# A change to a kernel

A Trainium2 kernel in raw Bass. Each change is traced through the code before it is run; then its result is given, and at the end why.

## The inputs

The reference program's inputs, by name, type and shape:

~~~text
L0_attn_x: float32 [8, 512, 128]
L0_attn_P_q: float32 [16, 128, 64]
L0_attn_P_k: float32 [16, 128, 64]
L0_attn_P_v: float32 [16, 128, 64]
L0_attn_P_o: float32 [16, 128, 64]
L0_ffn_Wqkv: float32 [6, 128, 3072]
L0_ffn_q_scale: float32 [6, 64]
L0_ffn_k_scale: float32 [6, 64]
L0_ffn_Wo: float32 [6, 1024, 128]
L0_ffn_ln_g: float32 [6, 128]
L0_ffn_ln_b: float32 [6, 128]
L0_ffn_W1: float32 [6, 128, 682]
L0_ffn_b1: float32 [6, 682]
L0_ffn_W2: float32 [6, 341, 128]
L0_ffn_b2: float32 [6, 128]
~~~

## The kernel

This version passes the check below. Parts that the changes do not touch are left out, as marked.

~~~python
from contextlib import ExitStack
import numpy as np
import concourse.bass as bass
from concourse import mybir
F32 = mybir.dt.float32
F32R = mybir.dt.float32r
BF16 = mybir.dt.bfloat16
ALU = mybir.AluOpType
ACT = mybir.ActivationFunctionType
AX = mybir.AxisListType
NB = 8
T = 512
D = 128
P = 128
MT = T // P
H = 16
DH = 64
DEPTH = 6
WIN = 32
G = 4
HG = H // G
CQ = HG * DH
WP = T // (2 * WIN)
KW = 3 * WIN
XC = WIN + T
# ... lines 26 to 28 left out
STEPS = H
NEG = -1e30
LN_EPS = 1e-5
def ge(engine, sem, count):
    if isinstance(count, int) and count <= 0:
        return
    engine.wait_ge(sem, count)
# ... lines 36 to 40 left out
        self.group = b * G + c // HG
        self.g, self.m = self.pos // MT, self.pos % MT
        self.par, self.gpar = self.pos % 2, self.g % 2
def at(b, j, lag):
    c = j - lag
    if isinstance(b, int) and not 0 <= b * STEPS + c < NB * STEPS:
        return None
    return At(b, c)
# ... lines 49 to 58 left out
def tokens(X, batch):
    return X[:, batch * T:(batch + 1) * T] if isinstance(batch, int) else X[:, bass.ts(batch, T)]
F_XT, F_LOGITS, F_DIAGONAL, F_PROB = 14, 1, 2, 2
def first_attention(nc, dram, X, ident, banks):
    with ExitStack() as ctx:
        sb = lambda name, shape, dt=F32: ctx.enter_context(nc.sbuf_tensor("f_" + name, shape, dt))
        sem = lambda name: ctx.enter_context(nc.semaphore("f_" + name))
# ... lines 66 to 70 left out
        x_cur = sb("x_cur", [P, T])
        xh, xl = sb("xh", [P, 2, T], F32R), sb("xl", [P, 2, T], F32R)
        yh, yl = sb("yh", [P, 2, T], F32R), sb("yl", [P, 2, T], F32R)
        E = sb("E", [P, 2, MT, T])
        diag_only = sb("diag_only", [P, MT, P])
        ident_b, mask_b, mask_f = sb("ident_b", [P, P], BF16), sb("mask_b", [P, P], BF16), sb("mask_f", [P, P])
        negmax, esum = sb("negmax", [P, 2, MT]), sb("esum", [P, 4, MT])
        ediag, erec = sb("ediag", [P, 2, MT]), sb("erec", [P, 2, MT])
        prob, prob_all = sb("prob", [P, MT, H]), sb("prob_all", [P, MT, H])
        V = sb("V", [P, MT, H * DH])
        O = sb("O", [P, 2, T])
        OT = sb("OT", [P, 2, MT, P])
# ... lines 83 to 85 left out
        p_y, p_s, p_v, p_t, p_z = banks[0], banks[1:5], banks[5], banks[6], banks[7]
# ... lines 87 to 91 left out
        v_ready, v_out, o_ready, ot_ready, ot_out, z_ready = (sem(n) for n in ("v_ready", "v_out", "o_ready", "ot_ready", "ot_out", "z_ready"))
        sum_ready, stats_ready, aggr_ready, var_ready, rstd_ready, x_out = (sem(n) for n in ("sum_ready", "stats_ready", "aggr_ready", "var_ready", "rstd_ready", "x_out"))
        half_set = sem("half_set")
        with nc.Block() as block:
# ... lines 96 to 108 left out
            def _(pe):
                pe.wait_ge(loaded, 96)
                for q in range(4):
                    for h in range(4 * q, 4 * q + 4):
                        ins = pe.matmul(p_s[q][:, h % 4 * P:(h % 4 + 1) * P], pq_sb[:, h * D:(h + 1) * D],
                                        pk_sb[:, h * D:(h + 1) * D], start=True, stop=True)
                    ins.then_inc(m_made, 1)
                def transpose_x(b):
                    ge(pe, xc_ready, b * 16)
                    x = X if isinstance(b, int) and b == 0 else x_cur
                    for i in range(MT):
                        ins = pe.transpose(p_t[:, i * P:(i + 1) * P], x[:, i * P:(i + 1) * P], ident[:, :])
# ... lines 121 to 124 left out
                def step(b, j, odd):
                    a = at(b, j, 0)
                    def next_x():
# ... lines 128 to 131 left out
                    def logits():
                        s = at(b, j, F_LOGITS)
                        if s:
                            pe.wait_ge(yl_ready, s.k + 1)
                            for i in range(MT):
# ... lines 137 to 141 left out
                                pe.matmul(p_s[i][:, q], ident_b[:, :], mask_b[:, :], start=False, stop=True,
                                          skip_group_check=True).then_inc(logits_ready, 1)
                    def projected():
                        if a:
# ... lines 146 to 150 left out
                            pe.matmul(p_y[:, :], mh[:, a.pos, :], xl[:, odd, :], start=False, stop=True).then_inc(y_ready, 1)
                    def values():
                        if a and j >= 8:
                            i, half = divmod(j - 8, 2)
# ... lines 155 to 158 left out
                            pe.matmul(p_v[:, :], xh[:, odd, q], pvl[:, c], start=False, stop=True).then_inc(v_ready, 1)
                    def out_projection():
                        o = at(b, j, STEPS)
                        if o and 5 <= j < 13:
                            i, half = divmod(j - 5, 2)
# ... lines 164 to 166 left out
                            for c in range(4):
                                ins = pe.matmul(p_z[:, i * P:(i + 1) * P], OT[:, half, c, :], po_sb[:, 4 * half + c, :],
                                                start=(half + c == 0), stop=(half == 1 and c == 3))
                            ins.then_inc(z_ready, 1)
                    def transposes():
                        o = at(b, j, STEPS)
                        if o and 4 <= j < 12:
# ... lines 174 to 177 left out
                            for c in range(4):
                                ins = pe.transpose(p_t[:, c * P:(c + 1) * P], O[:, j % 2, c * P:(c + 1) * P], ident[:, :])
                            ins.then_inc(ot_ready, 1)
# ... lines 181 to 184 left out
            def _(act):
                act.wait_ge(loaded, 96)
                for q in range(4):
                    act.wait_ge(m_made, q + 1)
                    act.activation(mh[:, 4 * q:4 * q + 4, :], p_s[q][:, :].rearrange("p (a b) -> p a b", a=4),
                                   ACT.Copy, scale=8.0).then_inc(w_hi, 1)
                act.activation(pvh[:, :], pv_sb[:, :], ACT.Copy).then_inc(w_hi, 1)
                def high_x(b, odd):
                    act.wait_ge(xt_ready, b + 1)
                    act.activation(xh[:, odd, :], p_t[:, :], ACT.Copy).then_inc(xh_ready, 1)
                high_x(0, 0)
                def step(b, j, odd):
# ... lines 197 to 199 left out
                    def high_y():
                        if a:
                            act.wait_ge(y_ready, a.k + 1)
                            ge(act, logits_ready, (a.k - 1) * MT)
                            act.activation(yh[:, a.par, :], p_y[:, :], ACT.Copy).then_inc(yh_ready, 1)
                    def exps():
                        s = at(b, j, F_LOGITS)
                        if s:
                            for i in range(MT):
# ... lines 209 to 213 left out
                                act.activation(E[:, s.par, i, 0:w], p_s[i][:, 0:w], ACT.Exp, bias=negmax[:, s.par, i:i + 1],
                                               accum_out=esum[:, s.pos % 4, i:i + 1]).then_inc(exp_ready, 1)
                    def values():
                        if a and j >= 8:
                            i, half = divmod(j - 8, 2)
                            act.wait_ge(v_ready, b * 8 + j - 7)
                            ge(act, o_ready, (b - 1) * 8 + j - 7)
                            act.activation(V[:, i, half * T:half * T + T], p_v[:, :], ACT.Copy).then_inc(v_out, 1)
                    def transposed():
                        o = at(b, j, STEPS)
                        if o and 4 <= j < 12:
                            act.wait_ge(ot_ready, o.batch * 8 + j - 3)
                            ge(act, z_ready, o.batch * 8 + j - 5)
                            act.activation(OT[:, j % 2, :, :], p_t[:, :].rearrange("p (c t) -> p c t", c=4),
                                           ACT.Copy).then_inc(ot_out, 1)
# ... lines 229 to 232 left out
            def _(pool):
                pool.memset(mhalf[:, :], -0.5).then_inc(half_set, 1)
                pool.wait_ge(half_set, 1)
                def step(b, j, odd):
                    o = at(b, j, STEPS)
                    if o and 3 <= j < 11:
                        i, half = divmod(j - 3, 2)
                        pool.wait_ge(v_out, o.batch * 8 + j - 2)
                        pool.wait_ge(all_ready, o.batch + 1)
                        ge(pool, ot_ready, o.batch * 8 + j - 4)
                        heads = prob_all[:, i, 8 * half:8 * half + 8].unsqueeze(2).to_broadcast([P, 8, DH])
                        pool.tensor_tensor(O[:, half, :].rearrange("p (h f) -> p h f", f=DH),
                                           V[:, i, half * T:half * T + T].rearrange("p (h f) -> p h f", f=DH),
                                           heads, ALU.mult).then_inc(o_ready, 1)
# ... lines 247 to 251 left out
            def _(dve):
# ... lines 253 to 255 left out
                for q in range(4):
                    dve.wait_ge(w_hi, q + 1)
                    dve.scalar_tensor_tensor(ml[:, 4 * q:4 * q + 4, :].rearrange("p a b -> p (a b)"), p_s[q][:, :], 8.0,
                                             mh[:, 4 * q:4 * q + 4, :].rearrange("p a b -> p (a b)").bitcast(F32),
                                             ALU.mult, ALU.subtract).then_inc(w_lo, 1)
                dve.wait_ge(w_hi, 5)
                dve.tensor_tensor(pvl[:, :], pv_sb[:, :], pvh[:, :].bitcast(F32), ALU.subtract).then_inc(w_lo, 1)
                def low_x(b, odd):
                    dve.wait_ge(xh_ready, b + 1)
                    dve.tensor_tensor(xl[:, odd, :], p_t[:, :], xh[:, odd, :].bitcast(F32), ALU.subtract).then_inc(xl_ready, 1)
                low_x(0, 0)
                def step(b, j, odd):
# ... lines 268 to 275 left out
                    def diagonals():
                        g = at(b, j, F_DIAGONAL)
                        if g:
                            for i in range(MT):
# ... lines 280 to 283 left out
                                dve.scalar_tensor_tensor(diag_only[:, i, :], E[:, g.par, i, i * P:(i + 1) * P], 1.0, ident[:, :], ALU.mult,
                                                         ALU.mult, accum_out=ediag[:, g.par, i:i + 1]).then_inc(diag_ready, 1)
                    def maxima():
                        s = at(b, j, F_LOGITS)
                        if s:
                            for i in range(MT):
# ... lines 290 to 292 left out
                                dve.tensor_reduce(negmax[:, s.par, i:i + 1], p_s[i][:, 0:(i + 1) * P], AX.X, ALU.max,
                                                  negate=True).then_inc(max_ready, 1)
                    def probs():
                        r = at(b, j, F_PROB)
                        if r:
                            dve.reciprocal(erec[:, r.par, :], esum[:, r.pos % 4, :]).then_inc(rec_ready, 1)
                            dve.wait_ge(rec_ready, r.k + 1)
                            dve.wait_ge(diag_ready, (r.k + 1) * MT)
                            dve.tensor_tensor(prob[:, :, r.pos], ediag[:, r.par, :], erec[:, r.par, :],
                                              ALU.mult).then_inc(prob_ready, 1)
                            if r.pos == H - 1:
                                dve.wait_ge(prob_ready, r.k + 1)
                                ge(dve, o_ready, r.batch * 8)
                                dve.tensor_copy(prob_all[:, :, :], prob[:, :, :]).then_inc(all_ready, 1)
                    def norms():
                        o = at(b, j, STEPS)
                        if o and j == 13:
                            dve.wait_ge(z_ready, (o.batch + 1) * 8)
                            ge(dve, x_out, o.batch)
                            dve.tensor_tensor(xn[:, :], tokens(X, o.batch), p_z[:, :], ALU.add).then_inc(sum_ready, 1)
                            dve.wait_ge(sum_ready, o.batch + 1)
                            statistics(dve, xn, st, ag, ve, stats_ready, aggr_ready, var_ready, o.batch)
                        if o and j == 14:
                            normalise(dve, xn, ag, rstd, rstd_ready, tokens(X, o.batch), x_out, o.batch)
                    for stage in (diagonals, low_y, maxima, norms, probs):
                        stage()
                every_step(dve, step, STEPS)
def statistics(dve, x, st, ag, ve, stats_ready, aggr_ready, var_ready, n):
    for i in range(MT):
        ins = dve.bn_stats(st[:, i, :], x[:, i * D:(i + 1) * D])
    ins.then_inc(stats_ready, 1)
    dve.wait_ge(stats_ready, n + 1)
    dve.memset(ve[:, :], 0.0)
    for i in range(MT):
        ins = dve.bn_aggr(ag[:, i, :], st[:, i, :])
    ins.then_inc(aggr_ready, 1)
    dve.wait_ge(aggr_ready, n + 1)
    dve.tensor_scalar(ve[:, :], ag[:, :, 1], LN_EPS, None, ALU.add).then_inc(var_ready, 1)
def normalise(dve, x, ag, rstd, rstd_ready, out, done, n):
    dve.wait_ge(rstd_ready, n + 1)
    for i in range(MT):
        ins = dve.tensor_scalar(out[:, i * D:(i + 1) * D], x[:, i * D:(i + 1) * D], ag[:, i, 0:1], rstd[:, i:i + 1],
                                ALU.subtract, ALU.mult)
    ins.then_inc(done, 1)
class Weights:
    def __init__(self, nc, ctx):
        sb = lambda name, shape: ctx.enter_context(nc.sbuf_tensor(name, shape, F32))
        self.qkv = sb("w_qkv", [P, G, 3 * CQ])
        self.scales = sb("w_scales", [P, 2, DH])
        self.out = sb("w_out", [P, 8, D])
        self.w1 = sb("w_w1", [P, 2 * DI])
        self.w2 = sb("w_w2", [P, NF, D])
        self.cols = sb("w_cols", [P, 2 + 2 * NF])
        self.b2 = sb("w_b2", [P, D])
    def attention_loads(self, dram, layer):
        return ((self.qkv[:, :, :], dram["qkv"][layer]),
                (self.scales[:, :, :], dram["scales"][layer].partition_broadcast(P)))
    def feed_forward_loads(self, dram, layer):
# ... lines 351 to 357 stand in the diff
        made[name] = ctx.enter_context(nc.sbuf_tensor("a_" + name, shape, dt))
    for n in ("wh", "wl"):
        sb(n, [P, G, 3 * CQ], F32R)
    for n in ("tabs_c", "tabs_s", "rot_c", "rot_s"):
        sb(n, [P, MT, 2, DH])
    sb("masks_f", [P, 2, 4 * KW])
    sb("masks", [P, 2, 4 * KW], F32R)
    sb("ident_r", [P, P], F32R)
    sb("minus_half", [P, 2 * HG])
    sb("first_exp", [P, 1])
    sb("x_cur", [P, T])
    sb("xs", [P, T])
    for n in ("xh", "xl"):
        sb(n, [P, 2, XC], F32R)
# ... lines 372 to 382 stand in the diff
        sb(n, [P, 2, 4])
    sb("PT", [KW, 2, 4, P])
    sb("OT", [P, 2, 2, T])
    return made
def attention_constants(nc, dram, ctx, A, ident):
    sem = lambda name: ctx.enter_context(nc.semaphore("c_" + name))
    loaded, zeroed, made = sem("loaded"), sem("zeroed"), sem("made")
    with nc.Block() as block:
        @block.sync
        def _(sp):
            for dst, src in ((A["tabs_c"][:, :, :, :], "rot_cos"), (A["tabs_s"][:, :, :, :], "rot_sin"),
                             (A["masks_f"][:, :, :], "windows")):
                sp.dma_start(dst, dram[src]).then_inc(loaded, 16)
# ... lines 396 to 404 stand in the diff
                dve.memset(A[n][:, :, 0:WIN + 2].bitcast(F32), 0.0).then_inc(made, 1)
            dve.tensor_copy(A["ident_r"][:, :], ident[:, :]).then_inc(made, 1)
            dve.wait_ge(loaded, 48)
            dve.tensor_copy(A["masks"][:, :, :], A["masks_f"][:, :, :]).then_inc(made, 1)
            dve.wait_ge(made, 4)
def split_attention_weights(A, w, S, groups, act=None, dve=None):
    for g in range(*groups):
        if act:
            act.activation(A["wh"][:, g, :], w.qkv[:, g, :], ACT.Copy).then_inc(S["aw_hi"], 1)
        if dve:
            dve.wait_ge(S["aw_hi"], g + 1)
            dve.tensor_tensor(A["wl"][:, g, :], w.qkv[:, g, :], A["wh"][:, g, :].bitcast(F32), ALU.subtract)
    if dve and groups[1] == G:
        rot_c, rot_s, tabs_c, tabs_s = A["rot_c"], A["rot_s"], A["tabs_c"], A["tabs_s"]
        dve.tensor_tensor(rot_c[:, :, :, :].rearrange("p m s f -> p m (s f)"),
                          tabs_c[:, :, :, :].rearrange("p m s f -> p m (s f)"),
                          w.scales[:, :, :].rearrange("p s f -> p (s f)").unsqueeze(1).to_broadcast([P, MT, 2 * DH]),
                          ALU.mult)
        swap = lambda x: x.rearrange("p s (h f) -> p s h f", h=2)
        for m in range(MT):
            dve.tensor_tensor(swap(rot_s[:, m, :, :]), swap(tabs_s[:, m, :, :]), swap(w.scales[:, :, :])[:, :, ::-1, :],
                              ALU.mult)
# ... lines 427 to 447 stand in the diff
            def transpose_x(b):
                ge(pe, S["xc"], b * 16)
                x = X if isinstance(b, int) and b == 0 else x_cur
                for i in range(MT):
                    ins = pe.transpose(p_v[:, i * P:(i + 1) * P], x[:, i * P:(i + 1) * P], ident[:, :])
                ins.then_inc(S["xt"], 1)
            def step(b, j, odd):
                a = at(b, j, 0)
                def next_x():
                    if a and j == XT_STEP:
                        ge(pe, S["v_out"], a.k)
                        transpose_x(b + 1)
                def project():
                    if a:
# ... lines 462 to 468 stand in the diff
                        pe.matmul(p_qk[a.par][:, :], xh[:, odd, m], wl[:, g, 0:2 * CQ], start=False, stop=True).then_inc(S["qk"], 1)
                def values():
                    if a:
                        g = a.g
                        ge(pe, S["v_out"], a.k)
                        if j in (0, XT_STEP):
                            pe.wait_ge(S["xs"], b + 1 + (j > 0))
                        c = slice(2 * CQ, 3 * CQ)
                        for n in range(1 + (a.m == MT - 1)):
                            m = slice((a.m + n) * P, (a.m + n) * P + (WIN if n else P))
                            to = p_v[0:WIN if n else P, n * CQ:(n + 1) * CQ]
                            pe.matmul(to, xh[:, odd, m], wh[:, g, c], start=True, stop=False)
                            pe.matmul(to, xl[:, odd, m], wh[:, g, c], start=False, stop=False)
                            ins = pe.matmul(to, xh[:, odd, m], wl[:, g, c], start=False, stop=True)
                        ins.then_inc(S["v"], 1)
                def outputs():
                    o = at(b, j, LAG_O)
# ... lines 486 to 503 stand in the diff
                        for hp in range(2):
                            ins = pe.matmul(p_y[:, i * P:(i + 1) * P], OT[:, y.gpar, hp, i * P:(i + 1) * P],
                                            w.out[:, 2 * y.g + hp, :], start=(y.pos + hp == 0),
                                            stop=(y.g == G - 1 and hp == 1), skip_group_check=True)
                        ins.then_inc(S["y"], 1)
                def transpose_probs():
                    t = at(b, j, LAG_PT)
                    if t:
                        pe.wait_ge(S["pn"], t.k + 1)
                        ge(pe, S["pt_out"], t.k)
                        for n in range(4):
                            ins = pe.transpose(p_p[0:KW, n * P:(n + 1) * P], PN[:, t.par, n, :], ident[:, :])
                        ins.then_inc(S["pt"], 1)
                def transpose_qk():
# ... lines 518 to 541 stand in the diff
            transpose_x(0)
            every_step(pe, step, LAG_Y + 1)
        @block.scalar
        def _(act):
            def shift_x(b):
                act.wait_ge(S["xt"], b + 1)
                ge(act, S["xl"], b)
                act.activation(xs[0:64, :], p_v[0:64, :], ACT.Copy)
                act.activation(xs[64:P, 1:T], p_v[64:P, 0:T - 1], ACT.Copy).then_inc(S["xs"], 1)
            act.activation(A["first_exp"][:, :], minus_half[:, 0:1], ACT.Exp)
            act.wait_ge(S["x_pad"], 1)
            shift_x(0)
            def step(b, j, odd):
                a = at(b, j, 0)
                def next_x():
                    if a and j == XT_STEP:
                        shift_x(b + 1)
                def values():
                    v_ = at(b, j, 1)
# ... lines 561 to 573 stand in the diff
                        ge(act, S["summed"], a.k)
                        act.activation(sq[:, :], p_qk[a.par][:, :], ACT.Square).then_inc(S["sq"], 1)
                def exps():
                    s = at(b, j, LAG_E)
                    if s:
                        act.wait_ge(S["max"], s.k + 1)
                        ge(act, S["pn"], s.k - 1)
                        for n in range(4):
                            ins = act.activation(E[:, s.par, n, :], p_s[:, n * KW:(n + 1) * KW], ACT.Exp,
                                                 bias=negmax[:, s.par, n:n + 1], accum_out=esum[:, s.par, n:n + 1])
                        ins.then_inc(S["exp"], 1)
                def outputs():
                    o = at(b, j, LAG_O)
# ... lines 587 to 593 stand in the diff
                    t = at(b, j, LAG_PT)
                    if t:
                        act.wait_ge(S["pt"], t.k + 1)
# ... lines 597 to 629 stand in the diff
                    if s:
                        pool.wait_ge(S["rec"], s.k + 1)
                        ge(pool, S["pt"], s.k - 1)
# ... lines 633 to 639 stand in the diff
        def _(dve):
            def split_x(b, odd):
                dve.wait_ge(S["xs"], b + 1)
                dve.tensor_copy(xh[:, odd, WIN:XC], xs[:, :]).then_inc(S["xh"], 1)
                dve.wait_ge(S["xh"], b + 1)
                dve.tensor_tensor(xl[:, odd, WIN:XC], xs[:, :], xh[:, odd, WIN:XC].bitcast(F32),
                                  ALU.subtract).then_inc(S["xl"], 1)
            dve.memset(xs[:, 0:1], 0.0).then_inc(S["x_pad"], 1)
            split_x(0, 0)
            def step(b, j, odd):
                a = at(b, j, 0)
                def next_x():
                    if a and j == XT_STEP + 1:
                        split_x(b + 1, 1 - odd)
                def maxima():
                    s = at(b, j, LAG_E)
                    if s:
                        dve.wait_ge(S["logits"], s.k + 1)
# ... lines 658 to 690 stand in the diff
                        ge(dve, S["red"], a.k - 1)
                        dve.tensor_reduce(ssq[:, a.par, :], sq[:, :].rearrange("p (h f) -> p h f", f=DH), AX.X,
                                          ALU.add).then_inc(S["summed"], 1)
# ... lines 694 to 709 stand in the diff
                        dve.wait_ge(S["exp"], s.k + 1)
                        ge(dve, S["pn"], s.k - 1)
                        dve.reciprocal(erec[:, s.par, :], esum[:, s.par, :]).then_inc(S["rec"], 1)
                def residual():
                    y = at(b, j, LAG_Y)
# ... lines 715 to 725 stand in the diff
def clear(nc, sems):
    for s in sems:
        nc.sync.sem_clear(s)
    nc.all_engine_barrier()
def feed_forward(nc, dram, X, ident, banks, A, w, layer, S):
    with ExitStack() as ctx:
        sb = lambda name, shape, dt=F32: ctx.enter_context(nc.sbuf_tensor("d_" + name, shape, dt))
        w1h, w1l = sb("w1h", [P, 2 * DI], F32R), sb("w1l", [P, 2 * DI], F32R)
        minus_half = sb("minus_half", [P, MT])
        x_cur, y = A["x_cur"], A["sq"]
        xs, xn = A["v"][:, 0, :], A["r"][:, 0, :]
        st, ag = sb("st", [P, MT, 6]), sb("ag", [P, MT, 2])
        ve, rstd = sb("ve", [P, MT]), sb("rstd", [P, MT])
        xt, xh, xl = sb("xt", [P, T]), sb("xh", [P, T], F32R), sb("xl", [P, T], F32R)
        gate, h = sb("gate", [P, NF, T]), sb("h", [P, NF, T])
        p_x, p_n, p_h, p_y = banks[0], banks[1], banks[2:6], banks[7]
        p_r = banks[6]
        def every_batch(engine, step):
            for n in range(4):
                step(n)
            with engine.Fori(4, NB) as n:
                step(n)
            for n in range(NB, NB + 3):
                step(n)
        def run_stages(n, stages):
            for stage, lag in stages:
                if not isinstance(n, int) or 0 <= n - lag < NB:
                    stage(n - lag)
        with nc.Block() as block:
            @block.sync
            def _(sp):
                sp.dma_start(w.out[:, :, :], dram["wo"][layer]).then_inc(S["weights"], 16)
                with sp.Fori(1, NB) as b:
                    sp.wait_ge(S["xt"], b)
                    sp.dma_start(x_cur[:, :], tokens(X, b)).then_inc(S["xc"], 16)
                sp.wait_ge(S["weights"], 16)
            @block.tensor
            def _(pe):
                def transpose_x(b):
                    ge(pe, S["xc"], b * 16)
                    ge(pe, S["xs"], b)
                    x = X if isinstance(b, int) and b == 0 else x_cur
                    for i in range(MT):
                        ins = pe.transpose(p_x[:, i * P:(i + 1) * P], x[:, i * P:(i + 1) * P], ident[:, :])
                    ins.then_inc(S["xt"], 1)
                def back(b):
                    pe.wait_ge(S["xs"], b + 1)
                    ge(pe, S["normed"], b)
                    for i in range(MT):
                        ins = pe.transpose(p_n[:, i * P:(i + 1) * P], xs[:, i * P:(i + 1) * P], ident[:, :])
                    ins.then_inc(S["back"], 1)
                def again(b):
                    pe.wait_ge(S["normed"], b + 1)
                    ge(pe, S["affine"], b)
                    for i in range(MT):
                        ins = pe.transpose(p_r[:, i * P:(i + 1) * P], xn[:, i * P:(i + 1) * P], ident[:, :])
                    ins.then_inc(S["again"], 1)
                def up(b):
                    pe.wait_ge(S["xl"], b + 1)
                    if isinstance(b, int) and b == 0:
                        pe.wait_ge(S["w_lo"], 1)
                    for c, (o, n) in enumerate(FCH):
                        for part in range(2):
# ... lines 789 to 791 left out
                            col = slice(DI * (1 - part) + o, DI * (1 - part) + o + n)
                            pe.matmul(bank[0:n, :], w1h[:, col], xh[:, :], start=True, stop=False)
                            pe.matmul(bank[0:n, :], w1l[:, col], xh[:, :], start=False, stop=False)
                            pe.matmul(bank[0:n, :], w1h[:, col], xl[:, :], start=False, stop=True).then_inc(S["up"], 1)
                def down(b):
                    ge(pe, S["x_out"], b)
                    for c, (o, n) in enumerate(FCH):
                        pe.wait_ge(S["h"], b * NF + c + 1)
                        for i in range(MT):
                            ins = pe.matmul(p_y[:, i * P:(i + 1) * P], h[0:n, c, i * P:(i + 1) * P], w.w2[0:n, c, :],
                                            start=(c + i == 0), stop=(c == NF - 1), skip_group_check=True)
                    ins.then_inc(S["down"], 1)
# ... lines 804 to 807 left out
            def _(act):
                def shift(b):
                    act.wait_ge(S["xt"], b + 1)
                    ge(act, S["back"], b)
                    act.activation(xs[0:64, :], p_x[0:64, :], ACT.Copy)
                    act.activation(xs[64:P, 1:T], p_x[64:P, 0:T - 1], ACT.Copy).then_inc(S["xs"], 1)
# ... lines 814 to 827 left out
                act.activation(w1h[:, :], w.w1[:, :], ACT.Copy).then_inc(S["w_hi"], 1)
# ... lines 829 to 831 left out
            def _(pool):
                pool.memset(minus_half[:, :], -0.5).then_inc(S["const_made"], 1)
                pool.wait_ge(S["const_made"], 1)
                def power(b):
# ... lines 836 to 841 left out
            def _(dve):
                def products(b):
                    for c, (o, n) in enumerate(FCH):
# ... lines 845 to 847 left out
                        dve.scalar_tensor_tensor(h[0:n, c, :], p_h[2 * (c % 2) + 1][0:n, :],
                                                 w.cols[0:n, 3 + 2 * c:4 + 2 * c], gate[0:n, c, :], ALU.add,
                                                 ALU.mult).then_inc(S["h"], 1)
# ... lines 851 to 854 left out
                def split(b):
                    dve.wait_ge(S["affine"], b + 1)
                    ge(dve, S["up"], b * 2 * NF)
                    dve.tensor_copy(xh[:, :], xt[:, :]).then_inc(S["xh"], 1)
                    dve.wait_ge(S["xh"], b + 1)
                    dve.tensor_tensor(xl[:, :], xt[:, :], xh[:, :].bitcast(F32), ALU.subtract).then_inc(S["xl"], 1)
                def residual(b):
                    dve.wait_ge(S["down"], b + 1)
                    dve.tensor_tensor(y[:, :].rearrange("p (i d) -> p i d", d=D), p_y[:, :].rearrange("p (i d) -> p i d", d=D),
                                      w.b2[:, :].unsqueeze(1).to_broadcast([P, MT, D]), ALU.add).then_inc(S["x_out"], 1)
                    dve.wait_ge(S["x_out"], b + 1)
                    dve.tensor_tensor(tokens(X, b), tokens(X, b), y[:, :], ALU.add).then_inc(S["x_added"], 1)
# ... lines 867 to 873 left out
                dve.memset(xs[:, 0:1], 0.0).then_inc(S["pads"], 1)
# ... lines 875 to 879 left out
def last_norm(nc, X, X0, out):
    with ExitStack() as ctx:
        sb = lambda name, shape: ctx.enter_context(nc.sbuf_tensor("n_" + name, shape, F32))
        sem = lambda name: ctx.enter_context(nc.semaphore("n_" + name))
# ... lines 884 to 889 left out
        with nc.Block() as block:
            @block.vector
            def _(dve):
                for b in range(NB + 1):
                    if b < NB:
                        dve.wait_ge(x0_loaded, 16)
                        dve.tensor_tensor(X[:, b * T:(b + 1) * T], X[:, b * T:(b + 1) * T], x0[:, b, :],
                                          ALU.add).then_inc(sum_ready, 1)
# ... lines 898 to 909 left out
            def _(sp):
                sp.dma_start(x0[:, :, :], X0.rearrange("p (b t) -> p b t", b=NB)).then_inc(x0_loaded, 16)
                for b in range(NB):
                    sp.wait_ge(y_ready, b + 1)
                    sp.dma_start(out[:, b * MT:(b + 1) * MT, :], y[:, b, :].rearrange("p (n d) -> p n d", d=D)).then_inc(stored, 16)
                sp.wait_ge(stored, 16 * NB)
def build(nc, dram, out):
    with ExitStack() as ctx:
        X = ctx.enter_context(nc.sbuf_tensor("X", [P, NB * T], F32))
        ident = ctx.enter_context(nc.sbuf_tensor("ident", [P, P], F32))
        banks = [ctx.enter_context(nc.psum_tensor(f"bank{i}", [P, 512], F32)) for i in range(8)]
        X0 = nc.dram_tensor("x0_kept", (P, NB * T), F32).ap()
        ident_loaded = ctx.enter_context(nc.semaphore("ident_loaded"))
        with nc.Block() as block:
            @block.sync
            def _(sp):
                sp.dma_start(ident[:, :], dram["ident"]).then_inc(ident_loaded, 16)
                sp.wait_ge(ident_loaded, 16)
        first_attention(nc, dram, X, ident, banks)
        with ExitStack() as inner:
            w = Weights(nc, inner)
            A = attention_buffers(nc, inner)
            attention_constants(nc, dram, inner, A, ident)
            SA, sa = semaphores(nc, inner, "a_", ATTENTION_SEMS)
            SF, sf = semaphores(nc, inner, "d_", FEED_FORWARD_SEMS)
            kept = inner.enter_context(nc.semaphore("kept"))
            with nc.Block() as block:
                @block.sync
                def _(sp):
                    for dst, src in w.attention_loads(dram, DEPTH - 1) + ((w.out[:, :, :], dram["wo"][DEPTH - 1]),):
                        sp.dma_start(dst, src).then_inc(SF["weights"], 16)
                    sp.dma_start(X0, X[:, :]).then_inc(kept, 16)
                    sp.wait_ge(kept, 16)
                @block.scalar
                def _(act):
                    act.wait_ge(SF["weights"], 48)
                    split_attention_weights(A, w, SF, (0, G), act=act)
                @block.vector
                def _(dve):
                    dve.wait_ge(SF["weights"], 48)
# ... lines 950 to 957 left out
def tables():
# ... lines 959 to 963 left out
    half = np.arange(0, DH, 2, dtype=f)
# ... lines 965 to 971 left out
    both = lambda x: np.stack([x * scale * f(8.0), x * (f(1) / scale)], 1).reshape(MT, P, 2, DH).transpose(1, 0, 2, 3)
# ... lines 973 to 1008 left out
~~~

## The check

Each version is built for the chip and then run in the instruction-level simulator with its race detector on. The run must end, and the outputs must be finite and agree with the reference within bounds. A version can fail by a data race, a semaphore race, a deadlock, NaN or inf, wrong values, a read of memory that it has not written, or a refusal by the build. The simulator fills memory that was never written with NaN and refuses most reads of bytes that still belong to an earlier tile.

## Change 1, to the kernel above

~~~diff
--- before.py
+++ after.py
@@ -351,7 +351,7 @@
         return ((self.w1[:, :], dram["w1"][layer]), (self.w2[:, :, :], dram["w2"][layer]),
                 (self.cols[:, :], dram["cols"][layer]), (self.b2[:, :], dram["b2"][layer].partition_broadcast(P)))
 XT_STEP = 5
-LAG_R, LAG_A, LAG_T, LAG_S, LAG_E, LAG_PT, LAG_O, LAG_Y = 1, 2, 3, 7, 8, 10, 11, 15
+LAG_R, LAG_T, LAG_S, LAG_E, LAG_PT, LAG_O, LAG_Y = 1, 3, 5, 6, 8, 9, 11
 def attention_buffers(nc, ctx):
     made = {}
     def sb(name, shape, dt=F32):
@@ -372,11 +372,11 @@
     sb("sq", [P, 2 * CQ])
     for n in ("ssq", "ssqc", "rn"):
         sb(n, [P, 2, 2 * HG])
-    for n in ("qn", "u", "v", "r"):
+    for n in ("u", "v", "r"):
         sb(n, [P, 2, 2 * CQ])
-    sb("QT", [P, 2, 2, WP, P])
-    sb("KT", [P, 2, 2, XC])
-    sb("V", [KW, G, WP, CQ])
+    sb("QK", [P, 2, 4, XC])
+    for n in ("V_even", "V_odd"):
+        sb(n, [P, G, MT, CQ])
     sb("E", [P, 2, 4, KW])
     sb("PN", [P, 2, 4, KW])
     for n in ("negmax", "esum", "erec"):
@@ -396,9 +396,8 @@
         @block.gpsimd
         def _(pool):
             pool.memset(A["minus_half"][:, :], -0.5).then_inc(zeroed, 1)
-            pool.memset(A["QT"][:, :, :, :, :], 0.0).then_inc(zeroed, 1)
-            pool.memset(A["KT"][:, :, :, 0:WIN], 0.0).then_inc(zeroed, 1)
-            pool.wait_ge(zeroed, 3)
+            pool.memset(A["QK"][:, :, :, 0:WIN], 0.0).then_inc(zeroed, 1)
+            pool.wait_ge(zeroed, 2)
         @block.vector
         def _(dve):
             for n in ("xh", "xl"):
@@ -427,21 +426,33 @@
 def windowed_attention(nc, X, ident, banks, A, w, dram, layer, S):
     wh, wl, rot_c, rot_s, masks, ident_r, minus_half = (
         A[n] for n in ("wh", "wl", "rot_c", "rot_s", "masks", "ident_r", "minus_half"))
-    x_cur, xs, xh, xl, sq, ssq, ssqc, rn, qn, u, v, r = (
-        A[n] for n in ("x_cur", "xs", "xh", "xl", "sq", "ssq", "ssqc", "rn", "qn", "u", "v", "r"))
-    QT, KT, V, E, PN, negmax, esum, erec, PT, OT = (
-        A[n] for n in ("QT", "KT", "V", "E", "PN", "negmax", "esum", "erec", "PT", "OT"))
+    x_cur, xs, xh, xl, sq, ssq, ssqc, rn, u, v, r = (
+        A[n] for n in ("x_cur", "xs", "xh", "xl", "sq", "ssq", "ssqc", "rn", "u", "v", "r"))
+    QK, V_even, V_odd, E, PN, negmax, esum, erec, PT, OT = (
+        A[n] for n in ("QK", "V_even", "V_odd", "E", "PN", "negmax", "esum", "erec", "PT", "OT"))
     p_qk, p_v, p_t, p_s, p_p, p_o, p_y = banks[0:2], banks[2], banks[3], banks[4], banks[5], banks[6], banks[7]
     with nc.Block() as block:
         @block.sync
         def _(sp):
             for dst, src in w.feed_forward_loads(dram, layer) + w.attention_loads(dram, layer):
                 sp.dma_start(dst, src).then_inc(S["weights"], 16)
-            with sp.Fori(1, NB) as b:
-                sp.wait_ge(S["xt"], b)
-                sp.dma_start(x_cur[:, :], tokens(X, b)).then_inc(S["xc"], 16)
-            sp.wait_ge(S["xt"], NB)
-            sp.dma_start(x_cur[:, :], tokens(X, NB - 1)).then_inc(S["xc"], 16)
+            moved = [0, 0]
+            for b in range(NB):
+                for j in range(STEPS):
+                    a = at(b, j, 0)
+                    if j == 0:
+                        sp.wait_ge(S["xt"], b + 1)
+                        sp.dma_start(x_cur[:, :], tokens(X, min(b + 1, NB - 1))).then_inc(S["xc"], 16)
+                    done = S[f"v_moved{a.par}"]
+                    sp.wait_ge(S["v_out"], a.k + 1)
+                    ge(sp, done, moved[a.par])
+                    sp.dma_start(V_odd[0:64, a.g, a.m, :], V_even[64:P, a.g, a.m, :]).then_inc(done, 16)
+                    if a.m:
+                        sp.dma_start(V_odd[64:KW, a.g, a.m - 1, :], V_even[0:WIN, a.g, a.m, :]).then_inc(done, 16)
+                    moved[a.par] += 32 if a.m else 16
+            for i in range(2):
+                sp.wait_ge(S[f"v_moved{i}"], moved[i])
+            sp.wait_ge(S["xc"], 16 * NB)
             sp.wait_ge(S["weights"], 96)
         @block.tensor
         def _(pe):
@@ -462,7 +473,7 @@
                         if j == 0:
                             pe.wait_ge(S["xl"], b + 1)
                         ge(pe, S["sq"], a.k - 1)
-                        ge(pe, S["qn"], a.k - 1)
+                        ge(pe, S["v_rot"], a.k - 1)
                         m, g = slice(WIN + a.m * P, WIN + (a.m + 1) * P), a.g
                         pe.matmul(p_qk[a.par][:, :], xh[:, odd, m], wh[:, g, 0:2 * CQ], start=True, stop=False)
                         pe.matmul(p_qk[a.par][:, :], xl[:, odd, m], wh[:, g, 0:2 * CQ], start=False, stop=False)
@@ -486,18 +497,21 @@
                     if o:
                         pe.wait_ge(S["pt_out"], o.k + 1)
                         pe.wait_ge(S["v_out"], o.k - o.m + 4)
+                        pe.wait_ge(S["v_moved0"], (o.group + 1) * 48)
+                        pe.wait_ge(S["v_moved1"], (o.group + 1) * 64)
                         ge(pe, S["o_out"], o.k)
-                        hp, half = divmod(o.m, 2)
+                        half, hp = divmod(o.m, 2)
                         for n in range(4):
+                            V = (V_odd if n % 2 else V_even)[0:KW, o.g, 2 * half + n // 2, :]
                             for h in range(2):
                                 q, c = slice(64 * h, 64 * h + 64), hp * P + 64 * h
-                                ins = pe.matmul(p_o[q, n * 64:(n + 1) * 64], V[:, o.g, 4 * half + n, c:c + DH],
-                                                PT[:, o.par, n, q], start=True, stop=True)
+                                ins = pe.matmul(p_o[q, n * 64:(n + 1) * 64], V[:, c:c + DH], PT[:, o.par, n, q],
+                                                start=True, stop=True)
                         ins.then_inc(S["o"], 1)
                 def output_projection():
                     y = at(b, j, LAG_Y)
                     if y:
-                        pe.wait_ge(S["o_out"], y.k - y.m + 4)
+                        pe.wait_ge(S["o_out"], y.k - y.m + 2 * (y.m // 2) + 2)
                         if y.pos == 0:
                             ge(pe, S["x_out"], y.batch)
                         i = y.m
@@ -518,24 +532,24 @@
                     t = at(b, j, LAG_T)
                     if t:
                         pe.wait_ge(S["r"], t.k + 1)
-                        ge(pe, S["k_out"], t.k)
-                        ge(pe, S["q_out"], t.k)
+                        ge(pe, S["qk_out"], t.k)
                         for c in range(4):
                             ins = pe.transpose(p_t[:, c * P:(c + 1) * P], r[:, t.par, c * P:(c + 1) * P], ident[:, :])
                         ins.then_inc(S["qkt"], 1)
                 def logits():
                     s = at(b, j, LAG_S)
                     if s:
-                        pe.wait_ge(S["k_out"], s.k - s.m + 4)
-                        pe.wait_ge(S["q_out"], s.k - s.m + 4)
+                        half, hp = divmod(s.m, 2)
+                        pe.wait_ge(S["qk_out"], s.k - s.m + 2 * half + 2)
                         ge(pe, S["exp"], s.k)
-                        hp, half = divmod(s.m, 2)
                         pe.matmul(p_s[:, 0:4 * KW], ident_r[:, :], masks[:, int(half > 0), :], start=True, stop=True)
                         for n in range(4):
                             first = 64 * (4 * half + n)
-                            ins = pe.matmul(p_s[:, n * KW:(n + 1) * KW], QT[:, s.gpar, hp, 4 * half + n, :],
-                                            KT[:, s.gpar, hp, first:first + KW], start=False, stop=True,
-                                            skip_group_check=True)
+                            for h in range(2):
+                                q = slice(64 * h, 64 * h + 64)
+                                ins = pe.matmul(p_s[q, n * KW:(n + 1) * KW], QK[q, s.gpar, hp, WIN + first:WIN + first + 64],
+                                                QK[q, s.gpar, 2 + hp, first:first + KW], start=False, stop=True,
+                                                skip_group_check=True)
                         ins.then_inc(S["logits"], 1)
                 for stage in (project, next_x, outputs, transpose_probs, transpose_qk, values, logits, output_projection):
                     stage()
@@ -561,13 +575,9 @@
                     if v_:
                         act.wait_ge(S["v"], v_.k + 1)
                         ge(act, S["o"], v_.k - v_.m - 12)
-                        pair = 2 * v_.m
-                        act.activation(V[:, v_.g, pair, :], p_v[0:KW, 0:CQ], ACT.Copy)
-                        if v_.m:
-                            act.activation(V[64:KW, v_.g, pair - 1, :], p_v[0:WIN, 0:CQ], ACT.Copy)
                         if v_.m == MT - 1:
-                            act.activation(V[64:KW, v_.g, pair + 1, :], p_v[0:WIN, CQ:], ACT.Copy)
-                        act.activation(V[0:64, v_.g, pair + 1, :], p_v[64:P, 0:CQ], ACT.Copy).then_inc(S["v_out"], 1)
+                            act.activation(V_odd[64:KW, v_.g, v_.m, :], p_v[0:WIN, CQ:], ACT.Copy)
+                        act.activation(V_even[:, v_.g, v_.m, :], p_v[:, 0:CQ], ACT.Copy).then_inc(S["v_out"], 1)
                 def squares():
                     if a:
                         act.wait_ge(S["qk"], a.k + 1)
@@ -587,7 +597,7 @@
                     if o:
                         act.wait_ge(S["o"], o.k + 1)
                         ge(act, S["y"], o.k - o.m - 4)
-                        hp, half = divmod(o.m, 2)
+                        half, hp = divmod(o.m, 2)
                         act.activation(OT[:, o.gpar, hp, 4 * 64 * half:4 * 64 * (half + 1)], p_o[:, 0:4 * 64],
                                        ACT.Copy).then_inc(S["o_out"], 1)
                 def probs():
@@ -597,33 +607,35 @@
                         ge(act, S["o"], t.k - 1)
                         act.activation(PT[:, t.par, :, :], p_p[0:KW, :].rearrange("p (n q) -> p n q", n=4),
                                        ACT.Copy).then_inc(S["pt_out"], 1)
-                def keys():
+                def queries_and_keys():
                     t = at(b, j, LAG_T)
                     if t:
                         act.wait_ge(S["qkt"], t.k + 1)
                         ge(act, S["logits"], t.k - t.m - 4)
                         c = WIN + t.m * P
-                        act.activation(KT[:, t.gpar, :, c:c + P], p_t[:, 2 * P:].rearrange("p (h t) -> p h t", h=2),
-                                       ACT.Copy).then_inc(S["k_out"], 1)
-                for stage in (values, exps, next_x, squares, keys, outputs, probs):
+                        act.activation(QK[:, t.gpar, :, c:c + P], p_t[:, :].rearrange("p (h t) -> p h t", h=4),
+                                       ACT.Copy).then_inc(S["qk_out"], 1)
+                for stage in (values, exps, next_x, squares, queries_and_keys, outputs, probs):
                     stage()
             every_step(act, step, LAG_Y + 1)
         @block.gpsimd
         def _(pool):
             def step(b, j, odd):
-                def rotate():
+                def units():
                     a = at(b, j, LAG_R)
                     if a:
-                        pool.wait_ge(S["qn"], a.k + 1)
-                        ge(pool, S["r"], a.k - 1)
-                        view = lambda x: x[:, a.par, :].rearrange("p (s h f) -> p s h f", s=2, h=HG)
-                        tab = rot_c[:, a.m, :, :].unsqueeze(2).to_broadcast([P, 2, HG, DH])
-                        pool.tensor_tensor(view(u), view(qn), tab, ALU.mult).then_inc(S["u"], 1)
+                        pool.wait_ge(S["u"], a.k + 1)
+                        pool.wait_ge(S["rn"], a.k + 1)
+                        ge(pool, S["qkt"], a.k - 1)
+                        heads = lambda x: x.rearrange("p (h f) -> p h f", f=DH)
+                        pool.tensor_tensor(heads(r[:, a.par, :]), heads(u[:, a.par, :]),
+                                           rn[:, a.par, :].unsqueeze(2).to_broadcast([P, 2 * HG, DH]),
+                                           ALU.mult).then_inc(S["r"], 1)
                 def power():
                     a = at(b, j, 0)
                     if a:
                         pool.wait_ge(S["red"], a.k + 1)
-                        ge(pool, S["qn"], a.k - 1)
+                        ge(pool, S["r"], a.k - 1)
                         pool.tensor_tensor(rn[:, a.par, :], ssqc[:, a.par, :], minus_half[:, :], ALU.pow).then_inc(S["rn"], 1)
                 def probs():
                     s = at(b, j, LAG_E)
@@ -633,7 +645,7 @@
                         pool.tensor_tensor(PN[:, s.par, :, :], E[:, s.par, :, :],
                                            erec[:, s.par, :].unsqueeze(2).to_broadcast([P, 4, KW]),
                                            ALU.mult).then_inc(S["pn"], 1)
-                for stage in (rotate, power, probs):
+                for stage in (units, power, probs):
                     stage()
             every_step(pool, step, LAG_Y + 1)
         @block.vector
@@ -658,33 +670,25 @@
                         ge(dve, S["exp"], s.k - 1)
                         dve.tensor_reduce(negmax[:, s.par, :], p_s[:, 0:4 * KW].rearrange("p (n k) -> p n k", n=4), AX.X,
                                           ALU.max, negate=True).then_inc(S["max"], 1)
+                def cosines():
+                    if a:
+                        dve.wait_ge(S["qk"], a.k + 1)
+                        ge(dve, S["r"], a.k - 1)
+                        view = lambda x: x.rearrange("p (s h f) -> p s h f", s=2, h=HG)
+                        tab = rot_c[:, a.m, :, :].unsqueeze(2).to_broadcast([P, 2, HG, DH])
+                        dve.tensor_tensor(view(u[:, a.par, :]), view(p_qk[a.par][:, :]), tab, ALU.mult).then_inc(S["u_rot"], 1)
+                def sines():
+                    if a:
+                        ge(dve, S["u"], a.k - 1)
+                        halves = lambda x: x.rearrange("p (s h t f) -> p s h t f", s=2, h=HG, t=2)
+                        tab = rot_s[:, a.m, :, :].rearrange("p s (t f) -> p s t f", t=2).unsqueeze(2).to_broadcast([P, 2, HG, 2, DH // 2])
+                        dve.tensor_tensor(halves(v[:, a.par, :]), halves(p_qk[a.par][:, :])[:, :, :, ::-1, :], tab,
+                                          ALU.mult).then_inc(S["v_rot"], 1)
                 def add():
-                    c = at(b, j, LAG_A)
-                    if c:
-                        dve.wait_ge(S["u"], c.k + 1)
-                        dve.wait_ge(S["v_rot"], c.k + 1)
-                        ge(dve, S["qkt"], c.k - 1)
-                        dve.tensor_tensor(r[:, c.par, :], u[:, c.par, :], v[:, c.par, :], ALU.add).then_inc(S["r"], 1)
-                def units():
-                    c = at(b, j, LAG_R)
-                    if c:
-                        dve.wait_ge(S["rn"], c.k + 1)
-                        ge(dve, S["u"], c.k - 1)
-                        ge(dve, S["v_rot"], c.k - 1)
-                        heads = lambda x: x.rearrange("p (h f) -> p h f", f=DH)
-                        dve.tensor_tensor(heads(qn[:, c.par, :]), heads(p_qk[c.par][:, :]),
-                                          rn[:, c.par, :].unsqueeze(2).to_broadcast([P, 2 * HG, DH]),
-                                          ALU.mult).then_inc(S["qn"], 1)
-                def sines():
-                    c = at(b, j, LAG_R)
-                    if c:
-                        dve.wait_ge(S["qn"], c.k + 1)
-                        ge(dve, S["v_rot"], c.k - 1)
-                        ge(dve, S["r"], c.k - 1)
-                        halves = lambda x: x.rearrange("p (s h t f) -> p s h t f", s=2, h=HG, t=2)
-                        tab = rot_s[:, c.m, :, :].rearrange("p s (t f) -> p s t f", t=2).unsqueeze(2).to_broadcast([P, 2, HG, 2, DH // 2])
-                        dve.tensor_tensor(halves(v[:, c.par, :]), halves(qn[:, c.par, :])[:, :, :, ::-1, :], tab,
-                                          ALU.mult).then_inc(S["v_rot"], 1)
+                    if a:
+                        dve.wait_ge(S["u_rot"], a.k + 1)
+                        dve.wait_ge(S["v_rot"], a.k + 1)
+                        dve.tensor_tensor(u[:, a.par, :], u[:, a.par, :], v[:, a.par, :], ALU.add).then_inc(S["u"], 1)
                 def norms():
                     if a:
                         dve.wait_ge(S["sq"], a.k + 1)
@@ -694,16 +698,6 @@
                         dve.wait_ge(S["summed"], a.k + 1)
                         ge(dve, S["rn"], a.k - 1)
                         dve.tensor_scalar(ssqc[:, a.par, :], ssq[:, a.par, :], 1e-24, None, ALU.max).then_inc(S["red"], 1)
-                def queries():
-                    t = at(b, j, LAG_T)
-                    if t:
-                        dve.wait_ge(S["k_out"], t.k + 1)
-                        ge(dve, S["logits"], t.k - t.m - 4)
-                        for h in range(2):
-                            q = slice(64 * h, 64 * h + 64)
-                            ins = dve.tensor_copy(QT[q, t.gpar, :, 2 * t.m:2 * t.m + 2, q],
-                                                  p_t[q, 0:2 * P].rearrange("p (h w t) -> p h w t", h=2, w=2))
-                        ins.then_inc(S["q_out"], 1)
                 def reciprocals():
                     s = at(b, j, LAG_E)
                     if s:
@@ -715,11 +709,11 @@
                     if y and y.pos == STEPS - 1:
                         dve.wait_ge(S["y"], y.k + 1)
                         dve.tensor_tensor(tokens(X, y.batch), tokens(X, y.batch), p_y[:, :], ALU.add).then_inc(S["x_out"], 1)
-                for stage in (maxima, add, units, sines, reciprocals, norms, queries, next_x, residual):
+                for stage in (maxima, cosines, norms, reciprocals, sines, next_x, add, residual):
                     stage()
             every_step(dve, step, LAG_Y + 1)
-ATTENTION_SEMS = ("x_pad xs xc weights xt xh xl k_out q_out pt_out v_out o_out o y pn pt exp "
-                  "logits r qkt sq qn qk v max red u rec rn v_rot summed x_out").split()
+ATTENTION_SEMS = ("x_pad xs xc weights xt xh xl qk_out pt_out v_out v_moved0 v_moved1 o_out o y pn pt exp "
+                  "logits r qkt sq qk v max red u u_rot rec rn v_rot summed x_out").split()
 def semaphores(nc, ctx, prefix, names):
     made = {n: ctx.enter_context(nc.semaphore(prefix + n)) for n in names}
     return made, list(made.values())
~~~

### Trace

**Step 1. Hunks in order.**
- Lags become R=1, T=3, S=5, E=6, PT=8, O=9, Y=11. `LAG_A` goes.
- `QT`, `KT`, `qn` go. `QK [P,2,4,XC]` arrives, and `V` becomes `V_even` and `V_odd [P,G,MT,CQ]`.
- Pool memsets: one for the `QK` pad, so `zeroed` waits for 2.
- SP: an unrolled loop loads `x_cur` and moves V rows by DMA, counted on `v_moved0/1`.
- PE: `project` waits `v_rot`, `outputs` waits the moves, `half, hp` swap roles, and logits use two K=64 matmuls per window.
- ACT: V copies shrink, and one copy fills `QK`.
- Pool: `units` makes `r`, and `power` waits `r`.
- DVE: `cosines` and `sines` read `p_qk` directly, `add` works in place on `u`, and the stage order changes.
- Semaphores: `qk_out`, `v_moved0/1` and `u_rot` are in; `k_out`, `q_out` and `qn` are out.

**Step 2. Space and pads.** Per partition, old QT 16384 + KT 8704 + qn 4096 + V 32768 = 61952 bytes. New QK 17408 + V pair 32768 = 50176. The total falls. Key columns 0:32 are zeroed by the Pool memset, and the block's `wait_ge(zeroed, 2)` matches two increments.

**Step 3. Does the SP loop count correctly?** `par = pos % 2` puts m=0,2 on `v_moved0`: 16+32 = 48 per group. It puts m=1,3 on `v_moved1`: 32+32 = 64. PE waits `(group+1)*48` and `(group+1)*64`. For group 0 that is 48 and 64; for group 31, 1536 and 2048, which are SP's final `moved` values. Could a later transfer fill an earlier count? `ge(sp, done, moved[a.par])` holds each step until all earlier increments of that parity have landed. The two DMAs of one step are only ever awaited together, so each wait needs the full sum, as the Trainium skill's DMA page asks.

**Step 4. Are the moved rows the right ones, and free?** Window pair w needs padded rows 64w to 64w+95. For w=2m these are rows 0:96 of block m, `V_even[0:KW]`. For w=2m+1 they are rows 64:128 of block m plus rows 0:32 of block m+1. The two DMAs supply these, and ACT writes the tail at m=3. `outputs` picks index `2*half + n//2`, giving 0,0,1,1 then 2,2,3,3. Reuse sixteen steps later is held by `ge(act, S["o"], v_.k - v_.m - 12)`. Since `o` itself waited for the moves, both the DMA reads and the old V reads are finished.

**Step 5. `x_cur`.** At b=0 SP waits `xt>=1` and loads batch 1; at b=7 it waits 8 and reloads batch 7. PE at (b,5) needs `xc >= (b+1)*16`, issued at SP step (b,0). SP at (b+1,0) needs `xt>=b+2`, made at (b,5). There is no cycle. Batch 7's residual follows PE's `xc>=128` wait at (7,5), so that read of X is ordered before it.

**Step 6. Logits operands.** Half 0 reads key columns 0 to 287. Blocks 0 and 1 fill 32 to 287, and the wait is `s.k - s.m + 2`. Half 1 reads 256 to 543 and waits for four blocks. Chunks 0,1 of `r` are queries and 2,3 keys, matching `hp` and `2+hp`. Could the two row tiles collide in `p_s`? Head h uses rows 64h and writes partitions 64h onward, so the two write different quadrants; the collision the skill's PSUM page measures is in one bank and quadrant. The mask matmul has set all the bits, so `start=False` adds. `QK` reuse waits `logits >= t.k - t.m - 4`, two groups back.

**Step 7. Output order.** OT columns `256*half` need both `hp` values of that half. `output_projection` waits `y.k - y.m + 2*(y.m//2) + 2`: for m=0 that is k+2, for m=3 it is k+1. PE step j needs output j-10 for m=0, which ACT handles in step j-1. This agrees.

**Step 8. Rotation buffers.** `u[par]` is rewritten after `r >= a.k-1`, when `units(k-2)` has read it. `v[par]` waits `u >= a.k-1`. `r[par]` waits `qkt`, and `rn[par]` waits `r`. `project` waits `sq` and `v_rot`, which cover ACT's read and DVE's later read of the bank. Normalising after the rotation commutes, since `rn` is one scalar per head.

**Step 9. Who else reads `p_qk[a.par]` while `cosines` does?** The old DVE reader, `units`, waited `S["rn"]`. That follows `red`, `summed` and `sq`, so ACT's Square had ended. The new one has:
- `dve.wait_ge(S["qk"], a.k + 1)`, then `ge(dve, S["r"], a.k - 1)`, then a read of `p_qk[a.par][:, :]`.

ACT's `squares` has:
- `act.wait_ge(S["qk"], a.k + 1)`, `ge(act, S["summed"], a.k)`, then a Square of the same `p_qk[a.par][:, :]`.

At k=0 the `r` count is -1 and `summed` is 0, so both are skipped. `values`, `exps` and `maxima` have no item at j=0. DVE and ACT are both released by `qk=1` and both read all 512 columns of bank 0 on all 128 partitions. At k=1 ACT also needs `summed>=1`, made by `norms(0)`; the `qk` wait is again common. Nothing makes either reader await the other.

**Step 10. Does a longer chain order them?** In a middle trip, k=20, ACT's `exps` waits `max` from DVE's `maxima`, which precedes `cosines`. That orders ACT after `maxima` only. `u_rot` is awaited by `add` on DVE alone. `sq` is awaited in `norms`, after `cosines` on the DVE queue. So `sines` is safely behind the Square, while `cosines` is not. The last trip, k=127, has the same waits.

**Step 11. Is a pair of reads a fault?** The skill's PSUM page counts ScalarE and VectorE reads of one bank and quadrant at once as a collision, with wrong data and an error raised. The removed `queries` also waited for `k_out` before reading `p_t`, keeping it behind ACT's read of that bank.

**Step 12. Remaining stalls.** DVE `norms(j)` waits `sq(j)`, after ACT `exps(j)`, which needs `maxima(j)`, earlier on DVE. Pool `units(k-1)` needs `u` and `rn` of the previous step. No cycle appears. The body of `every_step` is left out.

**Step 13. Weighing.** Data paths, counts and slots agree. The remaining fault is ACT's Square and DVE's `cosines` reading one `p_qk` bank with no order, met at k=0 on the first batch. The forecast is a PSUM bank conflict reported as a race. The doubt is whether the detector counts two reads.

Verdict before the run: it fails with a data race (chance of passing: 27 in 100).

### Result

The version failed with a data race.

~~~text
PsumBankConflict: PSUM bank conflict (core 0): Activation READ(bank0) and the earlier DVE READ(bank0) both use PSUM bank 0, partitions 0-31, and nothing orders them: the earlier instruction is DVE instruction #1569 and engine Activation is only synchronized with DVE instructions through #1568.
Prior Instruction I-13259 : DVE TensorTensor wait:S[a_qk]>=1 out=[dt.float32@a_u_set:[[1024, 128], [1, 512]]] in=[dt.float32@bank0_set:[[512, 128], [1, 512]], dt.float32@a_rot_c_set:[[512, 128], [64, 2], [0, 4], [1, 64]]] op=AluOpType.mult  update:S[a_u_rot]++1
Current Instruction I-11043 : ACT Activation wait:S[a_qk]>=1 out=[dt.float32@a_sq_set:[[512, 128], [1, 512]]] in=[dt.float32@bank0_set:[[512, 128], [1, 512]], 0, 1, 0] func=ActivationFunctionType.Square  update:S[a_sq]++1
~~~

## Trying a fix

Step 9 found this fault. The DVE TensorTensor I-13259 is `cosines`, ACT's I-11043 is `squares`; both wait only for `a_qk>=1` and read `bank0`. The repair makes `cosines` wait for `sq`, which also implies `qk`; `norms`, next on DVE, already waits for that count.

~~~diff
--- before.py
+++ after.py
@@ -673,5 +673,5 @@
                 def cosines():
                     if a:
-                        dve.wait_ge(S["qk"], a.k + 1)
+                        dve.wait_ge(S["sq"], a.k + 1)
                         ge(dve, S["r"], a.k - 1)
                         view = lambda x: x.rearrange("p (s h f) -> p s h f", s=2, h=HG)
~~~

The Square then ends before `cosines` reads the bank, and `sines` follows on the same queue. The next Square of that bank follows `project`, which waits for `v_rot`. A deadlock is unlikely: ACT's `exps` needs only `maxima`, still ahead of the new wait, and `norms` already stopped DVE there. No count or space changes. The remaining risk is a second fault hidden behind the stop at k=0, in the V moves or the split logits. Chance of passing: 82 in 100.

The patched version passed the check.

The run confirms that waiting for `sq` in `cosines` orders the two reads and that no second fault stops the check; the patched version was not run on a chip. The patch cures the fault and gives up the overlap of `cosines` with the Square. Placing `cosines` after `norms` in the stage tuple would by the printed waits give the same order; that was not run. The forecast's "needs only `maxima`" is false: `exps` also has `ge(act, S["pn"], s.k - 1)`, which earlier DVE work feeds.

## Why change 1 failed

The deciding rule comes from the Trainium skill's PSUM page: two engines on one bank and quadrant need an order, reads included. That page measured ScalarE-read with VectorE-read, their streams made to overlap, raising the error on every execute, mostly with wrong data. On a chip this kernel would be open to the same wherever the two reads overlap (not run). Before the change, `units` waited for `rn`, whose chain through `red` and `summed` began after the Square.

The trace in hindsight. Step 9 decided it, step 10 closed the longer chains, and step 11 supplied the rule on reads. Recounted, and they hold: the bytes 61952 and 50176, the sums 48, 64, 1536 and 2048, the key columns 0 to 287 and 256 to 543, and the waits k+2 and k+1. The doubt in step 13, whether the detector counts two reads, is settled: it does. Step 12 rests on the left-out body of `every_step`; the pass of the patched version supports its finding of no cycle, and with it the V moves, `QK` and the output order, which the patch leaves as they were.

To carry over. When a PSUM read moves from behind a derived result to directly behind the matmul's semaphore, look for another engine that may read or write the same bank and quadrant in that time, whatever it waits for, and require an order even between two reads.
